# A change to a kernel

A Trainium2 kernel in raw Bass. Each change is traced through the code before it is run; then its result is given, and at the end why.

## The inputs

From the reference program:

~~~python
kernel_name = 'mk_flamingo_gated_d1_seqx_r4_1186a5'
~~~

The reference program's inputs, by name, type and shape:

~~~text
x: float32 [32, 256, 256]
ctx_2048: float32 [32, 77, 512]
g_xattn: float32 [1]
g_ffn: float32 [1]
L0_xattn_Wq: float32 [256, 1024]
L0_xattn_Wkv: float32 [512, 2048]
L0_xattn_null_kv: float32 [2, 64]
L0_xattn_Wout: float32 [1024, 256]
L0_xattn_ln_scale: float32 [256]
L0_xattn_ln_bias: float32 [256]
L0_ffn_Wr: float32 [256, 32]
L0_ffn_br: float32 [32]
L0_ffn_Wg_s: float32 [256, 128]
L0_ffn_bg_s: float32 [128]
L0_ffn_Wu_s: float32 [256, 128]
L0_ffn_bu_s: float32 [128]
L0_ffn_Wd_s: float32 [128, 256]
L0_ffn_bd_s: float32 [256]
L0_ffn_Wg: float32 [32, 256, 128]
L0_ffn_bg: float32 [32, 128]
L0_ffn_Wu: float32 [32, 256, 128]
L0_ffn_bu: float32 [32, 128]
L0_ffn_Wd: float32 [32, 128, 256]
L0_ffn_bd: float32 [32, 256]
~~~

## The kernel

This version passes the check below. Parts that the changes do not touch are left out, as marked.

~~~python
from contextlib import ExitStack
import concourse.bass as bass
from concourse import mybir
F32 = mybir.dt.float32
F32R = mybir.dt.float32r
I32 = mybir.dt.int32
U32 = mybir.dt.uint32
ACT = mybir.ActivationFunctionType
ALU = mybir.AluOpType
AX = mybir.AxisListType
P = 128
B, N, D = 32, 256, 256
# ... lines 13 to 18 left out
TT = N // P
DC, CC = D // P, CTX // P
T = B * N
SCALE = DH ** -0.5
LN_EPS, OUT_EPS = 1e-5, 1e-6
ROUTED, TOPK = 32, 8
I = 128
EW = 2 * DC * I + D
PACKED = EW + 2
LOWEST = -3.0e38
PAGE = 512
# ... lines 30 to 37 stand in the diff
DEPTH = 4
CG, CBLOCKS = 8, 2
CGROUPS = B // CG
# ... lines 41 to 44 left out
CRING = ["K00", "K01", "C4"] + [f"K0{i}" for i in range(2, PAIRS)] + [f"K1{i}" for i in range(PAIRS)] + [
# ... lines 46 to 54 left out
REAL = [n for n in RING if n[0] != "-"]
HI = [n for n in REAL if n not in ("O", "L", "R")]
# ... lines 57 to 63 stand in the diff
    if not isinstance(b, int):
# ... lines 65 to 72 left out
def split_product(eng, out, left, right, start=True, stop=True):
    eng.matmul(out, left[0], right[0], start=start, stop=False)
    eng.matmul(out, left[1], right[0], start=False, stop=False)
    return eng.matmul(out, left[0], right[1], start=False, stop=stop)
def routed(name, b):
    return (b - 2) * len(ROUTE) + ROUTE.index(name) + 1
def iterations(eng, step, after_first=None):
# ... lines 80 to 99 left out
def context_phase(nc, ctx, dram, wq, wo, blank):
    def sb(name, shape, dt=F32):
        return ctx.enter_context(nc.sbuf_tensor(name, shape, dt))
# ... lines 103 to 109 stand in the diff
    ctxT = [sb(f"ctxT_{s}", [P, CC, CROWS], F32R) for s in "hl"]
# ... lines 111 to 114 left out
    w_hi, w_lo, made = sem("w_hi"), sem("w_lo"), sem("made0")
# ... lines 116 to 119 left out
    blank_made, filled = sem("blank_made"), sem("filled")
# ... lines 121 to 148 left out
    with nc.Block() as block:
        @block.sync
        def _(sp):
            def load_rows(t, g):
                sp.dma_start(rows[0:size(t), t, :], ctx_rows[bass.ds(g * CROWS + t * P, size(t)), :]).then_inc(rows_loaded[t], 16)
            def load_piece(i):
# ... lines 155 to 167 stand in the diff
                load_piece(i)
            def step(g):
                for name in CRING:
                    if not made_in(name, g):
                        continue
                    if name[0] == "K" and name[2] == str(PAIRS - 1):
                        i = int(name[1])
                        sp.wait_ge(act_read, at(C_ACT, name, g))
                        sp.dma_start(keys_out[:, bass.ds(g * CG + i * CBATCHES, CBATCHES), :], keys[:, i, :, :]).then_inc(keys_stored[i], 16)
                    elif name[0] == "V" and name[2] == "1":
                        t = int(name[1])
                        sp.wait_ge(dve_read, at(C_DVE, name, g))
                        sp.dma_start(dram["values"][bass.ds(g * CROWS + t * P, size(t)), :], values[0:size(t), t, :]).then_inc(values_stored[t], 16)
                    elif name[0] == "C":
                        t = int(name[1])
                        ahead = 1 if name == "C4" else 2
                        if not isinstance(g, int) or g + ahead < CGROUPS:
                            sp.wait_ge(full, at(CRING, name, g))
                            load_rows(t, g + ahead)
            step(-1)
            for i in range(CC, len(pieces)):
                load_piece(i)
# ... lines 190 to 202 stand in the diff
                sp.wait_ge(keys_stored[i], 16 * CGROUPS)
        @block.gpsimd
        def _(pool):
            pool.memset(ident[:, :], 0.0).then_inc(made, 1)
# ... lines 207 to 217 stand in the diff
            def split_high(i):
# ... lines 219 to 221 left out
            def step(g):
                for name in C_ACT:
                    if not made_in(name, g):
                        skip()
                        continue
                    act.wait_ge(full, at(CRING, name, g))
                    ps = bank(name)
                    if name[0] == "K":
                        i, pair = int(name[1]), int(name[2])
                        if pair == 0 and not (isinstance(g, int) and g == 0):
                            act.wait_ge(keys_stored[i], 16 * g)
                        last = act.activation(keys[:, i, :, pair * M:(pair + 1) * M],
                                              ps[:, 0:CCOLS].rearrange("p (b m) -> p b m", m=M), ACT.Copy)
                    else:
                        t = int(name[1])
                        last = act.activation(ctxT[0][:, :, t * P:t * P + size(t)],
                                              ps[:, :].rearrange("p (c r) -> p c r", c=CC)[:, :, 0:size(t)], ACT.Copy)
                    signal(last)
                    if name == "C4" and isinstance(g, int) and g == 0:
                        for i in range(CC, 2 * CC):
                            split_high(i)
# ... lines 243 to 345 left out
def attention_phase(nc, ctx, dram, wq, wo, blank, opened_by, ahead):
    def sb(name, shape, dt=F32):
        return ctx.enter_context(nc.sbuf_tensor(name, shape, dt))
    def sem(name):
        return ctx.enter_context(nc.semaphore(name))
# ... lines 351 to 379 left out
    rows = [sb(f"rows{i}", [P, TT, ROW]) for i in range(2)]
# ... lines 381 to 384 left out
    before = sb("before", [P, P], F32R)
# ... lines 386 to 392 left out
    picked = sb("picked", [P, TT, ROUTED])
    top = sb("top", [P, TT, TOPK])
    without_top = sb("without_top", [P, TT, ROUTED])
    mask = sb("mask", [P, TT, ROUTED], F32R)
# ... lines 397 to 399 left out
    scaled_inv = sb("scaled_inv", [P, TT])
    ones = sb("ones", [P, ROUTED])
    cursor = sb("cursor", [P, ROUTED])
    page_end = sb("page_end", [P, ROUTED])
# ... lines 404 to 410 left out
    over = sb("over", [P, TT, ROUTED])
    over_shift = sb("over_shift", [P, TT, ROUTED])
    slot = sb("slot", [P, TT, ROUTED])
    key = sb("key", [P, TT, ROUTED])
    top_key = sb("top_key", [P, TT, TOPK])
# ... lines 416 to 421 stand in the diff
    const_loaded, null_k_loaded, zeroed, made = sem("const_loaded"), sem("null_k_loaded"), sem("zeroed"), sem("made")
# ... lines 423 to 428 left out
    weights_stored = [sem(f"weights_stored{i}") for i in range(2)]
    minus_mean_done, shift_done = sem("minus_mean_done"), sem("shift_done")
    route_made, routing_set, filled = (
        sem("route_made"), sem("routing_set"), sem("filled2"))
# ... lines 433 to 447 left out
    weight_tiles = dram["weights"].rearrange("(b t p) e -> b p t e", t=TT, p=P)
# ... lines 449 to 470 left out
    with nc.Block() as block:
        @block.sync
        def _(sp):
# ... lines 474 to 494 left out
            def load_ahead():
                for dst, name in zip(weight_views(ahead["shared"]), ("Wg_s", "Wu_s", "Wd_s")):
                    src = dram[name] if name == "Wd_s" else dram[name].rearrange("(c p) i -> p c i", p=P)
# ... lines 498 to 500 left out
                with nc.allow_non_contiguous_dma(reason="two columns of 128 elements"):
                    for i, name in enumerate(("bg_s", "bu_s")):
                        sp.dma_start(ahead["shared_bias"][:, i:i + 1], dram[name].unsqueeze(1)).then_inc(ahead_loaded, 16)
            def step(b, par, h):
                if isinstance(b, int) and b == B - 2:
# ... lines 506 to 515 stand in the diff
                if within(b, 0, B - 2):
                    sp.wait_ge(values_lo, b + 1)
                    load_values(b + 1)
                if within(b, 2, B + 1):
                    sp.wait_ge(ring_lo, nth(LO, "N2", b))
                    for cols, part in zip(x2_cols, x2T):
                        sp.dma_start(cols[:, :, bass.ds((b - 2) * N, N)], part[:, :, :].bitcast(F32)).then_inc(x2_stored, 16)
                if within(b, 1, B):
                    sp.wait_ge(summed, b)
                    sp.dma_start(x1_tiles[b - 1], x1[:, :, :]).then_inc(x1_stored, 16)
                if within(b, 0, B - 1):
                    sp.dma_start(x_res[:, :, :], x_tiles[b]).then_inc(res_loaded, 16)
                if within(b, -1, B - 3):
                    sp.wait_ge(keys_lo, b + 2)
# ... lines 530 to 536 stand in the diff
            for i in range(2):
                sp.wait_ge(weights_stored[i], 16 * (B // 2))
                sp.wait_ge(scattered[i], 16 * TT * TOPK * (B // 2))
            sp.wait_ge(ahead_loaded, 112)
        @block.gpsimd
        def _(pool):
# ... lines 543 to 549 left out
            def prepare():
# ... lines 551 to 557 left out
                pool.memset(ones[:, :], 1.0).then_inc(routing_set, 1)
                pool.memset(cursor[:, :], 0.0).then_inc(routing_set, 1)
                pool.memset(page_end[:, :], 0.0).then_inc(routing_set, 1)
# ... lines 561 to 567 stand in the diff
            def make_rstd(i, batch):
                pool.wait_ge(var_done[i], batch + 1)
                pool.tensor_tensor(var_eps[i][:, :], mean_var[i][:, :, 1], eps_col[i][:, :], ALU.add).then_inc(eps_done[i], 1)
# ... lines 571 to 577 left out
            def scatter(b, par, picks):
                if not within(b, 3, B + 2):
                    return
                for k in picks:
                    t, n = k // TOPK, k % TOPK
                    pool.indirect_dma_start(dram["pages"], bass.IndirectOffsetOnAxis(ap=index[1 - par][:, t, n:n + 1].bitcast(U32), axis=0),
                                            rows[1 - par][:, t, :], None).then_inc(scattered[1 - par], 16)
            def step(b, par, h):
# ... lines 586 to 592 stand in the diff
                    scatter(b, par, range(0, 3))
                    normalise(0, b)
                    scatter(b, par, range(3, 6))
# ... lines 596 to 714 left out
        def _(dve):
# ... lines 716 to 756 left out
            def route(gap, b, par, h):
# ... lines 758 to 781 left out
                    dve.tensor_tensor(placed[:, :, :], bank("R")[:, 0:TT * ROUTED].rearrange("p (t e) -> p t e", t=TT),
                                      each_tile(cursor), ALU.add).then_inc(route_made, 1)
                    dve.tensor_tensor(next_end[:, :], bank("R")[:, TT * ROUTED:(TT + 1) * ROUTED], cursor[:, :],
                                      ALU.add).then_inc(route_made, 1)
# ... lines 786 to 818 left out
                elif gap == "T3b":
                    dve.wait_ge(route_made, routed("pages", b))
                    dve.scalar_tensor_tensor(out=key[:, :, :], in0=slot[:, :, :], scalar=1.0, in1=mask[:, :, :].bitcast(F32),
# ... lines 822 to 841 stand in the diff
                dve.wait_ge(ring_hi, nth(HI, name, b))
                for src, dst in destinations(name):
# ... lines 844 to 1002 left out
            def step(b, par, h):
                here = within(b, 0, B - 1)
                if here:
                    similarity(0, b)
                    similarity(1, b)
                for name in RING:
                    if within(b, -1, B + 1):
                        output(name, b, par)
                    if name == "T0a" and here:
                        similarity(2, b)
                        similarity(3, b)
            iterations(pe, step)
def expert_phase(nc, ctx, dram, opened_by, ahead):
    def sb(name, shape, dt=F32):
        return ctx.enter_context(nc.sbuf_tensor(name, shape, dt))
    def sem(name):
        return ctx.enter_context(nc.semaphore(name))
# ... lines 1020 to 1022 left out
    expert_no = sb("expert_no", [P, ROUTED])
# ... lines 1024 to 1028 left out
    owner_all = sb("owner_all", [P, PAGES], I32)
    owner = sb("owner", [P, PAGES])
    xin = [sb(f"xin{i}", [P, PQ, ROW]) for i in range(DEPTH)]
# ... lines 1032 to 1034 left out
    denseT = [[sb(f"dense{i}_{s}", [ROUTED + 1, PAGE], F32R) for s in "hl"] for i in range(DEPTH)]
    act_gate = [sb(f"act_gate{i}", [P, PAGE]) for i in range(2)]
# ... lines 1037 to 1046 stand in the diff
    made, table_set, owner_found, owner_stored, owner_loaded, owner_ready = (
        sem(n) for n in ("made2", "table_set", "owner_found", "owner_stored", "owner_loaded", "owner_ready"))
    gate_placed, hit_made = sem("gate_placed"), sem("hit_made")
    rows_loaded = [sem(f"rows_loaded{i}") for i in range(DEPTH)]
    w_loaded = [sem(f"w2_loaded{i}") for i in range(DEPTH)]
    xT_loaded = [sem(f"xT_loaded{i}") for i in range(2)]
# ... lines 1053 to 1071 stand in the diff
        if not isinstance(turn, int):
            return True
        return 0 <= DEPTH * turn + s + k < ROUNDS
    def is_dense(turn):
        return isinstance(turn, int) and turn < first_turn
    def number(turn, s):
        return DEPTH * turn + s
    def page_of(turn, s):
        return DEPTH * (turn - first_turn) + s
    def rounds(eng, step):
# ... lines 1082 to 1098 stand in the diff
            def load(turn, s):
                n = number(turn, s)
# ... lines 1101 to 1120 left out
                sp.dma_start(w_raw[s][:, :], dram["experts"][bass.ds(e, 1), :, :].rearrange("a p f -> p (a f)")).then_inc(w_loaded[s], 16)
# ... lines 1122 to 1129 stand in the diff
                        store_sums(*back)
                if exists(turn, s, 3):
                    ahead_of = moved_by(turn, s, 3)
                    if isinstance(turn, int) and DEPTH * turn + s + 3 == DENSE:
                        sp.wait_ge(owner_loaded, 32)
                    load(*ahead_of)
# ... lines 1136 to 1138 left out
            with nc.allow_non_contiguous_dma(reason="two columns of elements"):
                sp.dma_start(dram["owners"][0:P, :], owner_int[:, 0:1]).then_inc(owner_stored, 16)
                sp.dma_start(dram["owners"][P:PAGES, :], owner_int[0:PAGES - P, 1:2]).then_inc(owner_stored, 16)
            sp.wait_ge(owner_stored, 32)
# ... lines 1143 to 1167 stand in the diff
            pool.wait_ge(made, 1)
            pool.affine_select(out=ident[:, :], in_=ident[:, :], compare_op=ALU.not_equal, fill=1.0, base=0,
                               pattern=[[-1, P]], channel_multiplier=1).then_inc(made, 1)
            pool.iota(expert_no[:, :], [[1, ROUTED]], base=0, channel_multiplier=0, allow_small_or_imprecise_dtypes=True).then_inc(table_set, 1)
# ... lines 1172 to 1188 stand in the diff
                for s in range(DEPTH):
                    step(turn, s)
        @block.scalar
        def _(act):
# ... lines 1193 to 1203 left out
            def w_high(turn, s):
                act.wait_ge(w_loaded[s], weights_count(turn))
                if not (isinstance(turn, int) and turn == first_turn):
                    act.wait_ge(down_full, 2 * (number(turn, s) - DEPTH + 1))
# ... lines 1208 to 1223 stand in the diff
                if exists(turn, s, -2) and not is_dense(moved_by(turn, s, -2)[0]):
                    evict(*moved_by(turn, s, -2))
                if not exists(turn, s, 0):
                    return
                if exists(turn, s, 1) and not is_dense(moved_by(turn, s, 1)[0]):
                    w_high(*moved_by(turn, s, 1))
                act.wait_ge(gate_full, n + 1)
                if not (isinstance(n, int) and n < 2):
                    act.wait_ge(hidden_ready, n - 1)
                bias = shared_bias[:, 0:1] if is_dense(turn) else w_raw[s][:, EW:EW + 1]
                act.activation(act_gate[s % 2][:, :], gu[s % 2][0][:, :], ACT.Silu, bias=bias).then_inc(silu_done, 1)
                act.wait_ge(hidden_ready, n + 1)
                if not (isinstance(n, int) and n < 2):
                    act.wait_ge(down_full, 2 * (n - 1))
                act.activation(hid[s % 2][0][:, :], hidden[s % 2][:, :], ACT.Copy).then_inc(hid_hi, 1)
# ... lines 1239 to 1243 left out
        def _(dve):
# ... lines 1245 to 1257 left out
                dve.tensor_tensor(w_split[s][1][:, :], w_raw[s][:, 0:EW], w_split[s][0][:, :].bitcast(F32), ALU.subtract).then_inc(w_lo, 1)
# ... lines 1259 to 1306 stand in the diff
                bias = shared_bias[:, 1:2] if is_dense(turn) else w_raw[s][:, EW + 1:EW + 2]
                dve.scalar_tensor_tensor(out=hidden[s % 2][:, :], in0=gu[s % 2][1][:, :], scalar=bias, in1=act_gate[s % 2][:, :],
# ... lines 1309 to 1314 stand in the diff
            x_low(0, 0)
# ... lines 1316 to 1327 left out
                dve.tensor_copy(owner_int[:, i:i + 1], owner_sum[:, i:i + 1]).then_inc(owner_found, 1)
# ... lines 1329 to 1337 stand in the diff
                m = number(turn, s)
# ... lines 1339 to 1366 left out
            def down(turn, s):
# ... lines 1368 to 1376 stand in the diff
                w = shared_split if is_dense(turn) else w_split[s]
                for q in range(PQ):
# ... lines 1379 to 1381 left out
                    if is_dense(turn):
                        last = split_product(pe, yps[:, q, :], [t[:, cols] for t in denseT[s]], [b[:, :] for b in down_bias],
# ... lines 1384 to 1390 stand in the diff
                    gate_up(turn, s)
                if exists(turn, s, -1):
                    down(*moved_by(turn, s, -1))
# ... lines 1394 to 1397 left out
            step(turns, 0)
def layer(nc, dram):
# ... lines 1400 to 1406 stand in the diff
                 "shared_bias": sb("shared_bias", [P, 2]),
                 "down_bias_rows": sb("down_bias_rows", [ROUTED + 1, D]),
# ... lines 1409 to 1414 stand in the diff
                context_phase(nc, ctx, dram, wq, wo, blank)
# ... lines 1416 to 1422 left out
def kernel(**inputs):
# ... lines 1424 to 1427 left out
    arrays, dram = {}, {}
# ... lines 1429 to 1433 left out
    for name, array in arrays.items():
        dram[name[3:]] = nc.dram_tensor(name, array.shape, F32, kind="ExternalInput").ap()
    dram["out"] = nc.dram_tensor("out_dram", (B, N, D), F32, kind="ExternalOutput").ap()
    dram["keys"] = nc.dram_tensor("keys_dram", (B, P, PAIRS * M), F32, kind="Internal").ap()
    dram["values"] = nc.dram_tensor("values_dram", (B * M, INNER), F32, kind="Internal").ap()
    dram["x1"] = nc.dram_tensor("x1_dram", (T, D), F32, kind="Internal").ap()
    for part in "hl":
# ... lines 1441 to 1448 stand in the diff
~~~

## The check

Each version is built for the chip and then run in the instruction-level simulator with its race detector on. The run must end, and the outputs must be finite and agree with the reference within bounds. A version can fail by a data race, a semaphore race, a deadlock, NaN or inf, wrong values, a read of memory that it has not written, or a refusal by the build. The simulator fills memory that was never written with NaN and refuses most reads of bytes that still belong to an earlier tile.

## Change 1, to the kernel above

~~~diff
--- before.py
+++ after.py
@@ -30,8 +30,10 @@
 PQ = PAGE // P
 PAGES = T * TOPK // PAGE + ROUTED
 W_AT, ID_AT, ROW = D, D + ROUTED, 304
-TRASH = T
-FILL = 4
+UNCHOSEN = 1.0e30
+TRASH = T * TOPK
+FILL, KINDS = 4, 2
+PARTS = TRASH + KINDS * PAGE * ROUTED
 FIRST_FILLS = (ROUTED + FILL + FILL) // FILL
 DENSE = T // PAGE
 ROUNDS = DENSE + PAGES
@@ -57,7 +59,7 @@
 LO = [n for n in REAL if n not in ("O", "L", "R")]
 ROUTE = ["biased", "logits", "top", "without_top", "mask", "placed", "next_end", "divisor", "opened", "affinity", "over",
          "page", "picked", "moved", "total", "shift", "total_safe", "over_shift", "total_inv", "cursor", "grown",
-         "slot", "scaled_inv", "page_end", "pages", "key", "weight", "owner", "top_key", "index", "numbered", "number"]
+         "slot", "scaled_inv", "page_end", "pages", "key", "weight", "unchosen", "owner", "marked", "top_key", "index", "numbered", "number"]
 def runs(name, b):
     if name[0] == "-":
         return False
@@ -103,7 +105,7 @@
     def sem(name):
         return ctx.enter_context(nc.semaphore(name))
     ident = sb("ident0", [P, P])
-    blank_id = sb("blank_id", [P, PQ])
+    blank_id = sb("blank_id", [P, KINDS, PQ])
     wkv = [sb(f"wkv_{s}", [P, CC, 2 * INNER], F32R) for s in "hl"]
     stage = [sb(f"stage{i}", [P, PIECE]) for i in range(STAGES)]
     rows = sb("ctx_rows", [P, CTILES, CTX])
@@ -155,13 +157,10 @@
                 if i >= STAGES:
                     sp.wait_ge(w_lo, i - STAGES + 1)
                 sp.dma_start(staged(i), pieces[i][0]).then_inc(w_loaded[i % STAGES], 16)
-            def fill_pages(first, pages):
-                rows = dram["pages"][first * PAGE:(first + pages) * PAGE, :].rearrange("(a p q) f -> p a q f", p=P, q=PQ)
-                sp.dma_start(rows, blank[:, :, :].unsqueeze(1).broadcast_to([P, pages, PQ, ROW])).then_inc(filled, 16)
-            def clear_sums(i, block):
-                rows = dram[f"sums{i}"][block * PAGE:(block + 1) * PAGE, :].rearrange("(p q) f -> p q f", q=PQ)
-                with nc.allow_non_contiguous_dma(reason="rows of 1 KB"):
-                    sp.dma_start(rows, blank[:, :, 0:D]).then_inc(filled, 16)
+            def fill_pages(first):
+                for j in range(first, first + FILL, KINDS):
+                    rows = dram["pages"][j * PAGE:(j + KINDS) * PAGE, :].rearrange("(i p q) f -> p i q f", i=KINDS, p=P, q=PQ)
+                    sp.dma_start(rows, blank[:, :, :, :]).then_inc(filled, 16)
             for t in range(CTILES):
                 load_rows(t, 0)
             for i in range(CC):
@@ -190,13 +189,9 @@
             sp.wait_ge(blank_made, 2)
             for g in range(CGROUPS):
                 for i in range(g, FIRST_FILLS, CGROUPS):
-                    fill_pages(i * FILL, FILL)
-                for i in range(g, DENSE, CGROUPS):
-                    clear_sums(1, i)
+                    fill_pages(i * FILL)
                 step(g)
-            for i in range(2):
-                clear_sums(i, DENSE)
-            sp.wait_ge(filled, 16 * (FIRST_FILLS + DENSE + 2))
+            sp.wait_ge(filled, 16 * (FILL // KINDS) * FIRST_FILLS)
             for t in range(CTILES):
                 sp.wait_ge(values_stored[t], 16 * CGROUPS)
             for i in range(CBLOCKS):
@@ -207,11 +202,11 @@
             pool.wait_ge(made, 1)
             pool.affine_select(out=ident[:, :], in_=ident[:, :], compare_op=ALU.not_equal, fill=1.0, base=0,
                                pattern=[[-1, P]], channel_multiplier=1).then_inc(made, 1)
-            pool.memset(blank[:, :, :], 0.0).then_inc(made, 1)
-            pool.iota(blank_id[:, :], [[1, PQ]], base=TRASH, channel_multiplier=PQ, allow_small_or_imprecise_dtypes=True).then_inc(blank_made, 1)
+            pool.memset(blank[:, :, :, :], 0.0).then_inc(made, 1)
+            pool.iota(blank_id[:, :, :], [[ROUTED * PAGE, KINDS], [ROUTED, PQ]], base=TRASH, channel_multiplier=PQ * ROUTED, allow_small_or_imprecise_dtypes=True).then_inc(blank_made, 1)
             pool.wait_ge(made, 3)
             pool.wait_ge(blank_made, 1)
-            pool.tensor_copy(blank[:, :, ID_AT:ID_AT + 1].bitcast(I32), blank_id[:, :].unsqueeze(2)).then_inc(blank_made, 1)
+            pool.tensor_copy(blank[:, :, :, ID_AT], blank_id[:, :, :]).then_inc(blank_made, 1)
         @block.scalar
         def _(act):
             skip, signal = counted(C_ACT, act_read)
@@ -416,6 +411,8 @@
     grown = sb("grown", [P, ROUTED])
     index = [sb(f"index{i}", [P, TT, TOPK], I32) for i in range(2)]
     number = sb("number", [P, TT])
+    unchosen = sb("unchosen", [P, TT, ROUTED])
+    weight = [sb(f"weight{i}", [P, TT, ROUTED]) for i in range(2)]
     pT = [sb(f"pT_{s}", [J, PAIRS, N], F32R) for s in "hl"]
     sim = [ctx.enter_context(nc.psum_tensor(f"sim{i}", [P, 2, 512], F32)) for i in range(2)]
     ring = [ctx.enter_context(nc.psum_tensor(f"ring{i}", [P, 512], F32)) for i in range(NBANK)]
@@ -506,10 +503,10 @@
                     load_ahead()
                 if within(b, 0, PAGES // FILL - FIRST_FILLS - 1):
                     if within(b, 1, B):
-                        sp.wait_ge(filled, 16 * b)
-                    blank_rows = dram["pages"][bass.ds((FIRST_FILLS + b) * (FILL * PAGE), FILL * PAGE), :]
-                    sp.dma_start(blank_rows.rearrange("(a p q) f -> p a q f", p=P, q=PQ),
-                                 blank[:, :, :].unsqueeze(1).broadcast_to([P, FILL, PQ, ROW])).then_inc(filled, 16)
+                        sp.wait_ge(filled, 16 * (FILL // KINDS) * b)
+                    for i in range(0, FILL, KINDS):
+                        blank_rows = dram["pages"][bass.ds((FIRST_FILLS + b) * (FILL * PAGE) + i * PAGE, KINDS * PAGE), :]
+                        sp.dma_start(blank_rows.rearrange("(i p q) f -> p i q f", i=KINDS, p=P, q=PQ), blank[:, :, :, :]).then_inc(filled, 16)
                 if within(b, -1, B - 3):
                     sp.wait_ge(applied[0], b + 2)
                     sp.dma_start(x_in[:, :, :], x_tiles[b + 2]).then_inc(x_loaded, 16)
@@ -530,7 +527,7 @@
                     load_keys(b + 2)
                 if within(b, 2, B + 1):
                     sp.wait_ge(route_made, routed("weight", b))
-                    sp.dma_start(weight_tiles[b - 2], rows[par][:, :, W_AT:ID_AT]).then_inc(weights_stored[par], 16)
+                    sp.dma_start(weight_tiles[b - 2], weight[par][:, :, :]).then_inc(weights_stored[par], 16)
             iterations(sp, step)
             sp.wait_ge(x1_stored, 16 * B)
             sp.wait_ge(x2_stored, 32 * B)
@@ -561,7 +558,7 @@
                 pool.memset(last_page[:, :], -1.0).then_inc(routing_set, 1)
                 for r in rows:
                     pool.memset(r[:, :, W_AT:ROW], 0.0).then_inc(routing_set, 1)
-                pool.iota(number[:, :], [[P, TT]], base=0, channel_multiplier=1, allow_small_or_imprecise_dtypes=True).then_inc(routing_set, 1)
+                pool.iota(number[:, :], [[P * TOPK, TT]], base=0, channel_multiplier=TOPK, allow_small_or_imprecise_dtypes=True).then_inc(routing_set, 1)
                 for t in (keys[:, :, :], *(v[:, :, :].bitcast(F32) for v in vv)):
                     last = pool.memset(t, 0.0)
                 last.then_inc(zeroed, 1)
@@ -586,7 +583,7 @@
                 if within(b, 3, B + 2):
                     pool.wait_ge(route_made, routed("number", b - 1))
                     if within(b, 4, B + 1):
-                        pool.wait_ge(filled, 16 * (b - 3))
+                        pool.wait_ge(filled, 16 * (FILL // KINDS) * (b - 3))
                 if within(b, 0, B - 1):
                     pool.wait_ge(values_hi, b + 1)
                     pool.tensor_tensor(value_part(1), values_by_head, value_part(0).bitcast(F32), ALU.subtract).then_inc(values_lo, 1)
@@ -822,20 +819,22 @@
                                              op0=ALU.add, op1=ALU.mult).then_inc(route_made, 1)
                     if within(b, 4, B + 1):
                         dve.wait_ge(weights_stored[par], 16 * (h - 1))
-                    dve.tensor_tensor(rows[par][:, :, W_AT:ID_AT], picked[:, :, :],
+                    dve.tensor_tensor(weight[par][:, :, :], picked[:, :, :],
                                       scaled_inv[:, :].unsqueeze(2).broadcast_to([P, TT, ROUTED]), ALU.mult).then_inc(route_made, 1)
+                    dve.tensor_scalar(unchosen[:, :, :], mask[:, :, :].bitcast(F32), 0.0, UNCHOSEN, ALU.is_equal, ALU.mult).then_inc(route_made, 1)
                 elif gap == "Q3":
-                    dve.wait_ge(route_made, routed("weight", b))
+                    dve.wait_ge(route_made, routed("unchosen", b))
                     dve.scalar_tensor_tensor(out=opened_by[:, bass.ds((b - 2) * ROUTED, ROUTED)], in0=page[:, :], scalar=1.0,
                                              in1=opened[:, :], op0=ALU.add, op1=ALU.mult).then_inc(route_made, 1)
+                    dve.tensor_tensor(rows[par][:, :, W_AT:ID_AT], weight[par][:, :, :], unchosen[:, :, :], ALU.add).then_inc(route_made, 1)
                     for t in range(TT):
                         last = dve.max(top_key[:, t, :], key[:, t, :])
                     last.then_inc(route_made, 1)
                 elif gap == "PV1a":
                     dve.wait_ge(route_made, routed("top_key", b))
                     dve.tensor_scalar(index[par][:, :, :], top_key[:, :, :], -1.0, None, ALU.add).then_inc(route_made, 1)
-                    dve.tensor_copy(rows[par][:, :, ID_AT].bitcast(I32), number[:, :]).then_inc(route_made, 1)
-                    dve.tensor_scalar(number[:, :], number[:, :], float(N), None, ALU.add).then_inc(route_made, 1)
+                    dve.tensor_copy(rows[par][:, :, ID_AT], number[:, :]).then_inc(route_made, 1)
+                    dve.tensor_scalar(number[:, :], number[:, :], float(N * TOPK), None, ALU.add).then_inc(route_made, 1)
             def low(name, b):
                 if not runs(name, b):
                     return skip()
@@ -1037,10 +1036,12 @@
     hidden = [sb(f"hidden{i}", [P, PAGE]) for i in range(2)]
     hid = [[sb(f"hid{i}_{s}", [P, PAGE], F32R) for s in "hl"] for i in range(2)]
     y = [sb(f"y{i}", [P, PQ, D]) for i in range(DEPTH)]
-    pick = sb("pick", [P, PQ, ROUTED])
-    row_weight = [sb(f"row_weight{i}", [P, PQ]) for i in range(DEPTH)]
+    earlier = sb("earlier", [P, ROUTED])
+    pick = sb("pick", [P, 2, PQ, ROUTED])
+    row_facts = [sb(f"row_facts{i}", [P, 2, PQ]) for i in range(DEPTH)]
     row_no = [sb(f"row_no{i}", [P, PQ], I32) for i in range(DEPTH)]
-    other = [sb(f"other{i}", [P, PQ, D]) for i in range(DEPTH)]
+    parts = [sb(f"parts{i}", [P, TOPK + 1, D]) for i in range(TT)]
+    out_rows = [sb(f"out_rows{i}", [P, D]) for i in range(TT)]
     xps = ctx.enter_context(nc.psum_tensor("xps", [P, DC, PAGE], F32))
     gu = [[ctx.enter_context(nc.psum_tensor(f"{n}{i}", [P, PAGE], F32)) for n in ("gate_ps", "up_ps")] for i in range(2)]
     yps = ctx.enter_context(nc.psum_tensor("yps", [P, PQ, D], F32))
@@ -1053,19 +1054,24 @@
     x_full, x_hi, x_lo, w_hi, w_lo = (sem(n) for n in ("x_full", "x_hi", "x_lo", "w2_hi", "w2_lo"))
     gate_full, up_full, silu_done, hidden_ready, hid_hi, hid_lo, down_full = (
         sem(n) for n in ("gate_full", "up_full", "silu_done", "hidden_ready", "hid_hi", "hid_lo", "down_full"))
-    act_out, dve_out, picked, row_ready = sem("act_out"), sem("dve_out"), sem("picked"), sem("row_ready")
+    act_out, dve_out, row_ready = sem("act_out"), sem("dve_out"), sem("row_ready")
+    earlier_made, picked, facts_made = sem("earlier_made"), sem("picked"), sem("facts_made")
     sums_stored = [sem(f"sums_stored{i}") for i in range(DEPTH)]
-    added = [sem(f"added{i}") for i in range(2)]
-    halves_loaded = [sem(f"halves_loaded{i}") for i in range(DEPTH)]
-    out_ready = sem("out_ready")
-    out_stored = [sem(f"out_stored{i}") for i in range(DEPTH)]
+    stored = [sem(f"stored{i}") for i in range(DEPTH)]
+    parts_loaded = [sem(f"parts_loaded{i}") for i in range(TT)]
+    combined = [sem(f"combined{i}") for i in range(TT)]
+    out_stored = [sem(f"out_stored{i}") for i in range(TT)]
     x2_cols = [dram[f"x2T_{s}"].rearrange("c p n -> p c n") for s in "hl"]
     x1_tiles = dram["x1"].rearrange("(n q p) d -> n p q d", q=PQ, p=P)
     weight_tiles = dram["weights"].rearrange("(n q p) e -> n p q e", q=PQ, p=P)
     page_rows = dram["pages"].rearrange("(n p q) f -> n p q f", q=PQ, p=P)
-    dense_sums = dram["sums0"][0:T, :].rearrange("(n q p) d -> n p q d", q=PQ, p=P)
+    dense_tiles = dram["dense"].rearrange("(n q p) d -> n p q d", q=PQ, p=P)
+    part_tiles = dram["parts"][0:TRASH, :].rearrange("(b t p k) d -> b t p k d", t=TT, p=P, k=TOPK)
+    dense_rows = dram["dense"].rearrange("(b t p) d -> b t p d", t=TT, p=P)
+    out_tiles = dram["out"].rearrange("b (t p) d -> b t p d", t=TT, p=P)
     first_turn = DENSE // DEPTH
     turns = ROUNDS // DEPTH
+    LAG = first_turn + ROUTED // DEPTH + 2
     def moved_by(turn, s, k):
         return turn + (s + k) // DEPTH, (s + k) % DEPTH
     def exists(turn, s, k):
@@ -1082,17 +1088,20 @@
         for turn in range(first_turn + 1):
             for s in range(DEPTH):
                 step(turn, s)
-        with eng.Fori(first_turn + 1, turns - 1) as turn:
+        with eng.Fori(first_turn + 1, LAG) as turn:
             for s in range(DEPTH):
                 step(turn, s)
+        with eng.Fori(LAG, turns - 1) as turn:
+            for s in range(DEPTH):
+                step(turn, s, turn - LAG)
         for s in range(DEPTH):
-            step(turns - 1, s)
+            step(turns - 1, s, turns - 1 - LAG)
     def rows_count(turn):
         return 32 * (turn + 1) if is_dense(turn) else 32 * first_turn + 16 * (turn - first_turn + 1)
     def weights_count(turn):
         return 16 * (turn - first_turn + 1)
-    def added_count(turn, s):
-        return 16 * PQ * (2 * (turn - first_turn) + s // 2 + 1)
+    def stored_count(turn):
+        return 16 * PQ * (turn - first_turn + 1)
     with nc.Block() as block:
         @block.sync
         def _(sp):
@@ -1122,8 +1131,23 @@
             def store_sums(turn, s):
                 n = number(turn, s)
                 sp.wait_ge(dve_out, n + 1)
-                sp.dma_start(dense_sums[n], y[s][:, :, :]).then_inc(sums_stored[s], 16)
-            def step(turn, s):
+                sp.dma_start(dense_tiles[n], y[s][:, :, :]).then_inc(sums_stored[s], 16)
+            def load_parts(batch, t, last_turn):
+                if not (isinstance(batch, int) and batch == 0):
+                    sp.wait_ge(combined[t], batch)
+                if t == 0:
+                    for i in range(DEPTH):
+                        sp.wait_ge(stored[i], stored_count(last_turn))
+                sp.dma_start(parts[t][:, 0:TOPK, :], part_tiles[batch, t]).then_inc(parts_loaded[t], 16)
+                sp.dma_start(parts[t][:, TOPK, :], dense_rows[batch, t]).then_inc(parts_loaded[t], 16)
+            def store_out(batch, t):
+                sp.wait_ge(combined[t], batch + 1)
+                sp.dma_start(out_tiles[batch, t], out_rows[t][:, :]).then_inc(out_stored[t], 16)
+            def step(turn, s, batch=None):
+                if batch is not None and s % 2 == 0:
+                    load_parts(batch, s // 2, turn - 2)
+                if batch is not None and s % 2 == 1:
+                    store_out(batch, s // 2)
                 if exists(turn, s, -2):
                     back = moved_by(turn, s, -2)
                     if is_dense(back[0]):
@@ -1143,25 +1167,13 @@
             sp.dma_start(owner_row[:, :], dram["owners"].rearrange("j a -> a j")).then_inc(owner_loaded, 16)
             sp.dma_start(owner_all[:, :], dram["owners"].rearrange("j a -> a j").broadcast_to([P, PAGES])).then_inc(owner_loaded, 16)
             rounds(sp, step)
-            chunks = T // PAGE
-            whole = [dram[f"sums{i}"][0:T, :].rearrange("(n p q) d -> n p q d", q=PQ, p=P) for i in range(2)]
-            out = dram["out"].rearrange("b (a p q) d -> (b a p q) d", p=1, q=1).rearrange("(n p q) d -> n p q d", q=PQ, p=P)
-            def load_halves(i):
-                if i >= DEPTH:
-                    sp.wait_ge(out_stored[i % DEPTH], 16 * (i // DEPTH))
-                for part, src in zip((y, other), whole):
-                    sp.dma_start(part[i % DEPTH][:, :, :], src[i]).then_inc(halves_loaded[i % DEPTH], 16)
-            for i in range(2):
-                sp.wait_ge(added[i], 16 * PQ * (PAGES // 2))
-            for i in range(DEPTH):
-                load_halves(i)
-            for i in range(chunks):
-                sp.wait_ge(out_ready, i + 1)
-                sp.dma_start(out[i], y[i % DEPTH][:, :, :]).then_inc(out_stored[i % DEPTH], 16)
-                if i + DEPTH < chunks:
-                    load_halves(i + DEPTH)
-            for i in range(DEPTH):
-                sp.wait_ge(out_stored[i], 16 * (chunks // DEPTH))
+            for batch in range(turns - LAG, B):
+                for t in range(TT):
+                    load_parts(batch, t, turns - 1)
+                for t in range(TT):
+                    store_out(batch, t)
+            for t in range(TT):
+                sp.wait_ge(out_stored[t], 16 * B)
         @block.gpsimd
         def _(pool):
             pool.memset(ident[:, :], 0.0).then_inc(made, 1)
@@ -1172,17 +1184,15 @@
             pool.iota(page_no[:, :], [[P, 2]], base=1, channel_multiplier=1, allow_small_or_imprecise_dtypes=True).then_inc(table_set, 1)
             def scatter(turn, s):
                 n = number(turn, s)
-                pool.wait_ge(dve_out, n + 1)
                 pool.wait_ge(act_out, n - DENSE + 1)
-                if isinstance(turn, int) and turn == first_turn and s < 2:
-                    for i in range(DEPTH):
-                        pool.wait_ge(sums_stored[i], 16 * first_turn)
-                else:
-                    pool.wait_ge(added[s % 2], added_count(*moved_by(turn, s, -2)))
+                pool.wait_ge(row_ready, n - DENSE + 1)
+                if n >= DENSE + KINDS:
+                    before = moved_by(turn, s, -KINDS)
+                    pool.wait_ge(stored[before[1]], stored_count(before[0]))
                 for q in range(PQ):
-                    pool.indirect_dma_start(dram[f"sums{s % 2}"], bass.IndirectOffsetOnAxis(ap=row_no[s][:, q:q + 1].bitcast(U32), axis=0),
-                                            y[s][:, q, :], None, compute_op=ALU.add).then_inc(added[s % 2], 16)
-            def step(turn, s):
+                    pool.indirect_dma_start(dram["parts"], bass.IndirectOffsetOnAxis(ap=row_no[s][:, q:q + 1].bitcast(U32), axis=0),
+                                            y[s][:, q, :], None).then_inc(stored[s], 16)
+            def step(turn, s, batch=None):
                 if not is_dense(turn):
                     scatter(turn, s)
             for turn in range(turns):
@@ -1208,16 +1218,17 @@
                 act.activation(w_split[s][0][:, :], w_raw[s][:, 0:EW], ACT.Copy).then_inc(w_hi, 1)
             def evict(turn, s):
                 m = number(turn, s)
-                act.wait_ge(down_full, 2 * m + 1)
                 act.wait_ge(row_ready, m - DENSE + 1)
                 if isinstance(turn, int) and turn == first_turn:
                     act.wait_ge(sums_stored[s], 16 * first_turn)
                 else:
-                    act.wait_ge(added[s % 2], added_count(turn - 1, s))
-                for q in range(PQ // 2):
-                    last = act.activation(y[s][:, q, :], yps[:, q, :], ACT.Copy, scale=row_weight[s][:, q:q + 1])
+                    act.wait_ge(stored[s], stored_count(turn - 1))
+                for q in range(PQ):
+                    if q % 2 == 0:
+                        act.wait_ge(down_full, 2 * m + 1 + q // 2)
+                    last = act.activation(y[s][:, q, :], yps[:, q, :], ACT.Copy, scale=row_facts[s][:, 0, q:q + 1])
                 last.then_inc(act_out, 1)
-            def step(turn, s):
+            def step(turn, s, batch=None):
                 n = number(turn, s)
                 if exists(turn, s, 1):
                     x_high(*moved_by(turn, s, 1))
@@ -1259,48 +1270,49 @@
             def evict(turn, s):
                 m = number(turn, s)
                 dve.wait_ge(down_full, 2 * (m + 1))
-                if is_dense(turn):
-                    if turn > 0:
-                        dve.wait_ge(sums_stored[s], 16 * turn)
-                    for a in range(0, PQ, 2):
-                        last = dve.tensor_tensor(y[s][:, a:a + 2, :], yps[:, a:a + 2, :], xin[s][:, a:a + 2, 0:D], ALU.add)
-                    last.then_inc(dve_out, 1)
-                    return
-                if isinstance(turn, int) and turn == first_turn:
-                    dve.wait_ge(sums_stored[s], 16 * first_turn)
-                else:
-                    dve.wait_ge(added[s % 2], added_count(turn - 1, s))
-                dve.wait_ge(row_ready, m - DENSE + 1)
-                for q in range(PQ // 2, PQ):
-                    last = dve.tensor_scalar(y[s][:, q, :], yps[:, q, :], row_weight[s][:, q:q + 1], None, ALU.mult)
+                if turn > 0:
+                    dve.wait_ge(sums_stored[s], 16 * turn)
+                for a in range(0, PQ, 2):
+                    last = dve.tensor_tensor(y[s][:, a:a + 2, :], yps[:, a:a + 2, :], xin[s][:, a:a + 2, 0:D], ALU.add)
                 last.then_inc(dve_out, 1)
             def weigh(turn, s):
                 j = page_of(turn, s)
+                expert = owner[:, bass.ds(j, 1)]
+                weights = xin[s][:, :, W_AT:ID_AT]
+                dve.tensor_scalar(earlier[:, :], expert_no[:, :], expert, None, ALU.is_lt).then_inc(earlier_made, 1)
                 dve.wait_ge(rows_loaded[s], rows_count(turn))
-                if isinstance(turn, int) and turn == first_turn:
-                    if s == 0:
-                        dve.wait_ge(owner_loaded, 32)
-                        dve.tensor_copy(owner[:, :], owner_all[:, :]).then_inc(owner_ready, 1)
-                        dve.wait_ge(owner_ready, 1)
-                else:
-                    dve.wait_ge(added[s % 2], added_count(turn - 1, s))
-                dve.scalar_tensor_tensor(out=pick[:, :, :], in0=expert_no[:, :].unsqueeze(1).broadcast_to([P, PQ, ROUTED]),
-                                         scalar=owner[:, bass.ds(j, 1)], in1=xin[s][:, :, W_AT:ID_AT],
-                                         op0=ALU.is_equal, op1=ALU.mult).then_inc(picked, 1)
-                dve.tensor_copy(row_no[s][:, :], xin[s][:, :, ID_AT].bitcast(I32))
+                dve.scalar_tensor_tensor(out=pick[:, 0, :, :], in0=expert_no[:, :].unsqueeze(1).broadcast_to([P, PQ, ROUTED]),
+                                         scalar=expert, in1=weights, op0=ALU.is_equal, op1=ALU.mult)
+                dve.wait_ge(earlier_made, j + 1)
+                dve.scalar_tensor_tensor(out=pick[:, 1, :, :], in0=weights, scalar=UNCHOSEN / 2,
+                                         in1=earlier[:, :].unsqueeze(1).broadcast_to([P, PQ, ROUTED]),
+                                         op0=ALU.is_lt, op1=ALU.mult).then_inc(picked, 1)
                 dve.wait_ge(picked, j + 1)
-                dve.tensor_reduce(row_weight[s][:, :], pick[:, :, :], AX.X, ALU.add).then_inc(row_ready, 1)
-            def step(turn, s):
+                dve.tensor_reduce(row_facts[s][:, :, :], pick[:, :, :, :], AX.X, ALU.add).then_inc(facts_made, 1)
+                if not (isinstance(turn, int) and turn == first_turn):
+                    dve.wait_ge(stored[s], stored_count(turn - 1))
+                dve.wait_ge(facts_made, j + 1)
+                dve.tensor_tensor(row_no[s][:, :], xin[s][:, :, ID_AT], row_facts[s][:, 1, :], ALU.add).then_inc(row_ready, 1)
+            def combine(batch, t):
+                dve.wait_ge(parts_loaded[t], 32 * (batch + 1))
+                if not (isinstance(batch, int) and batch == 0):
+                    dve.wait_ge(out_stored[t], 16 * batch)
+                dve.tensor_reduce(out_rows[t][:, :], parts[t][:, :, :].rearrange("p k d -> p d k"), AX.X, ALU.add).then_inc(combined[t], 1)
+            def step(turn, s, batch=None):
                 n = number(turn, s)
                 if exists(turn, s, 1):
                     x_low(*moved_by(turn, s, 1))
-                if exists(turn, s, -2):
+                if exists(turn, s, -2) and is_dense(moved_by(turn, s, -2)[0]):
                     evict(*moved_by(turn, s, -2))
                 if not exists(turn, s, 0):
                     return
                 if exists(turn, s, 1) and not is_dense(moved_by(turn, s, 1)[0]):
                     w_low(*moved_by(turn, s, 1))
                 if not is_dense(turn):
+                    if isinstance(turn, int) and turn == first_turn and s == 0:
+                        dve.wait_ge(owner_loaded, 32)
+                        dve.tensor_copy(owner[:, :], owner_all[:, :]).then_inc(owner_ready, 1)
+                        dve.wait_ge(owner_ready, 1)
                     weigh(turn, s)
                 dve.wait_ge(silu_done, n + 1)
                 dve.wait_ge(up_full, n + 1)
@@ -1309,6 +1321,8 @@
                                          op0=ALU.add, op1=ALU.mult).then_inc(hidden_ready, 1)
                 dve.wait_ge(hid_hi, n + 1)
                 dve.tensor_tensor(hid[s % 2][1][:, :], hidden[s % 2][:, :], hid[s % 2][0][:, :].bitcast(F32), ALU.subtract).then_inc(hid_lo, 1)
+                if batch is not None and s % 2 == 1:
+                    combine(batch, s // 2)
             for x in xin:
                 last = dve.tensor_copy(x[:, :, ID_AT:ID_AT + 1], gate[:, :].unsqueeze(1).broadcast_to([P, PQ, 1]))
             last.then_inc(gate_placed, 1)
@@ -1329,9 +1343,9 @@
             rounds(dve, step)
             for s in range(2):
                 step(turns, s)
-            for i in range(T // PAGE):
-                dve.wait_ge(halves_loaded[i % DEPTH], 32 * (i // DEPTH + 1))
-                dve.tensor_tensor(y[i % DEPTH][:, :, :], y[i % DEPTH][:, :, :], other[i % DEPTH][:, :, :], ALU.add).then_inc(out_ready, 1)
+            for batch in range(turns - LAG, B):
+                for t in range(TT):
+                    combine(batch, t)
         @block.tensor
         def _(pe):
             def turn_rows(turn, s):
@@ -1368,9 +1382,9 @@
                 m = number(turn, s)
                 pe.wait_ge(hid_lo, m + 1)
                 if not (isinstance(m, int) and m == 0):
-                    pe.wait_ge(dve_out, m)
-                    before = moved_by(turn, s, -1)
-                    if not is_dense(before[0]):
+                    if is_dense(moved_by(turn, s, -1)[0]):
+                        pe.wait_ge(dve_out, m)
+                    else:
                         pe.wait_ge(act_out, m - DENSE)
                 if is_dense(turn):
                     pe.wait_ge(x_lo, DC * (m + 1))
@@ -1384,7 +1398,7 @@
                                              start=False, stop=True)
                     if q % 2 == 1:
                         last.then_inc(down_full, 1)
-            def step(turn, s):
+            def step(turn, s, batch=None):
                 if exists(turn, s, 1):
                     turn_rows(*moved_by(turn, s, 1))
                 if exists(turn, s, 0):
@@ -1400,7 +1414,6 @@
     with ExitStack() as across:
         def sb(name, shape, dt=F32):
             return across.enter_context(nc.sbuf_tensor(name, shape, dt))
-        blank = sb("blank", [P, PQ, ROW])
         opened_by = sb("opened_by", [P, B * ROUTED])
         ahead = {"shared": sb("shared", [P, EW]),
                  "shared_split": [sb(f"shared_{s}", [P, EW], F32R) for s in "hl"],
@@ -1409,6 +1422,7 @@
                  "down_bias": [sb(f"down_bias_{s}", [ROUTED + 1, D], F32R) for s in "hl"],
                  "gate": sb("gate_ffn", [P, 1])}
         with ExitStack() as weights:
+            blank = weights.enter_context(nc.sbuf_tensor("blank", [P, KINDS, PQ, ROW], F32))
             wq = [weights.enter_context(nc.sbuf_tensor(f"wq_{s}", [P, DC, INNER], F32R)) for s in "hl"]
             wo = [weights.enter_context(nc.sbuf_tensor(f"wo_{s}", [P, PAIRS, D], F32R)) for s in "hl"]
             with ExitStack() as ctx:
@@ -1441,8 +1455,8 @@
         dram[f"x2T_{part}"] = nc.dram_tensor(f"x2T_{part}_dram", (DC, P, T), F32, kind="Internal").ap()
     dram["weights"] = nc.dram_tensor("weights_dram", (T, ROUTED), F32, kind="Internal").ap()
     dram["pages"] = nc.dram_tensor("pages_dram", (PAGES * PAGE, ROW), F32, kind="Internal").ap()
-    for i in range(2):
-        dram[f"sums{i}"] = nc.dram_tensor(f"sums{i}_dram", (T + PAGE, D), F32, kind="Internal").ap()
+    dram["dense"] = nc.dram_tensor("dense_dram", (T, D), F32, kind="Internal").ap()
+    dram["parts"] = nc.dram_tensor("parts_dram", (PARTS, D), F32, kind="Internal").ap()
     dram["owners"] = nc.dram_tensor("owners_dram", (PAGES, 1), I32, kind="Internal").ap()
     layer(nc, dram)
     return run_bass_kernel_spmd(nc, [arrays], core_ids=[0]).results[0]["out_dram"]
~~~

### Trace

1. The hunks in order.
- Constants: adds `UNCHOSEN`, `KINDS`, `PARTS`; `TRASH` = T*TOPK.
- `ROUTE` gains "unchosen" and "marked".
- Context phase: `blank_id` and `blank` get a KINDS dim; `fill_pages` makes two DMAs per four pages; `clear_sums` goes; `filled` target changes; ID is stored as float.
- Attention: new `unchosen`, `weight[2]`; fills, `filled` counts, weight store, `number`, route gaps T3b, Q3, PV1a.
- Expert buffers: `earlier`, `pick`, `row_facts`, `parts`, `out_rows`; `other` and `row_weight` go.
- Semaphores: `stored`, `parts_loaded`, `combined`, `earlier_made`, `facts_made`; `added`, `halves_loaded`, `out_ready` go.
- `rounds` splits at `LAG` and passes `batch`.
- SP: `load_parts`, `store_out`, tail. Pool: `scatter` is a plain write. ACT: evicts all four q. DVE: dense eviction only, `weigh`, `combine`. PE: wait in `down`.
- `blank` moves to the `weights` stack; DRAM `dense` and `parts` replace `sums0/1`.

2. Numbers: T=8192, PAGES=128+32=160, DENSE=16, ROUNDS=176, turns=44, first_turn=4, LAG=4+8+2=14. TRASH=65536, PARTS=65536+2*512*32=98304.

3. Blank ids. The iota gives 65536 + kind*16384 + p*128 + q*32. A blank row has zero weights, all below UNCHOSEN/2, so `row_facts[:,1]` counts experts below the owner, 0 to 31 for a valid owner. Maximum: 65536+16384+16256+96+31 = 98303, the last row. Could an unopened page have owner 32? The lines making the owner are left out; the printed load indexes `dram["experts"][bass.ds(e, 1)...]`, which needs a valid expert. All values are below 2^24, and the Trainium skill says VectorE is exact there.

4. Real ids. `number` is (t*128+p)*8, plus 2048 per batch. Chosen columns hold their weight, the others `weight + 1e30`. `is_lt` against 5e29 times `earlier` counts chosen experts before the owner: rank 0..7. With eight chosen, each token fills its eight part rows once. The first `pick` half zeroes other columns: 0*1e30 = 0, finite.

5. Can two scatters write one DRAM row unordered? Trash rows of the same owner, row and kind can repeat. Page parity equals s%2, and fills place kind 0 on even pages. `scatter` waits `stored[before[1]]` for round n-2; n=18 waits `stored[0]` >= 64. Same-kind pages form a chain, other-kind pages have disjoint trash, and real rows are unique. Pool's loop is plain Python, so `if n >= DENSE + KINDS` is a static test. Closed.

6. `filled`. Context issues 10*2 DMAs and waits 320. Attention issues two per b for b=0..29, each pair after `filled` >= 32*b. Pool waits 32*(b-3), so a wait cannot be met by a later pair: that pair starts only when the former is complete. At b=33 it waits 960, all 60 DMAs, so `blank` is no longer read when its space is released. Pages filled: 40+120=160.

7. Routing order. Code order is key, weight, unchosen, then owner, marked, top_key, then index, numbered, number: it matches `ROUTE`. Q3 waits "unchosen", which lies after weight and key. The store reads `weight[par]` after "weight"; its next overwrite waits `weights_stored[par]`. The write into `rows` moves later within the same DVE stream, and the scatter waits "number". Does the row buffer's reuse wait still stand before it? That wait is in left-out lines, but the new write comes after the old write's place, so whatever covered it covers this one.

8. `weigh`. `earlier` is waited on by `earlier_made` >= j+1, both `pick` halves by `picked`, `row_facts` by `facts_made`. Suspicion: `row_facts[s]` is rewritten before the wait on `stored[s]`, while ACT read it as a scale in the previous turn. For round n, ACT evicted n-4 in its step n-2, before that step's `hid_hi`. DVE waited `hid_hi` >= n in step n-1. ACT is strict FIFO in the skill, so the reads are over. `row_no`, read by the DMA, is rewritten only after `stored[s]` >= stored_count(turn-1). `row_ready` now follows the last read of `xin`.

9. DVE lost its eviction of routed rounds, and with it a `down_full` wait. Who guards `hid[..][1]` against PE's `down(n-2)`? DVE waits `hid_hi` >= n+1; ACT, before that copy, waits `down_full` >= 2*(n-1). For `w_split[s][1]`, `w_high` waits `down_full` up to round n-3; the low part reads the high part, which ACT makes after that. The head of `w_low` is left out, but its operand needs that order.

10. PSUM. `yps` takes two banks, q=0,1 and q=2,3. ACT waits 2m+1 for the first and 2m+2 for the second, so it reads a bank PE has left. PE's `down(16)` waits `dve_out` >= 16, as dense round 15 was evicted by DVE. `down(17)` waits `act_out` >= 1. In the Fori, `is_dense` is False, giving `act_out` >= m-16. Counts agree.

11. `stored`. Each round adds 4*16 on `stored[s]`. ACT's `evict(turn,s)` waits stored_count(turn-1) before `act_out`, and the next scatter needs that `act_out`; increments of two turns do not mix.

12. Is LAG enough? After batch b at most 4(b+1)+32 pages are open, so indices end at 4(b+9)-1, turn 4+b+8 = b+12. `load_parts(batch, t, turn - 2)` at turn b+14 waits for turn b+12 on all four. At b=0: 64*9 on each. `dense` landed earlier: ACT at turn 4 waited every `sums_stored[s]` >= 64, then `act_out`, scatter, `stored`. Concurrent scatters of turns b+13 and b+14 touch other rows.

13. Deadlock? At SP step (14,0) round 58 is already issued. `stored` for turn 12 needs ACT's evict of (12,3) in step (13,1), which needs only earlier loads. `store_out` at (14,1) waits DVE's combine at the end of step (14,1), needing rows and weights of round 58, issued at (13,3). Middle trip, batch 15: `combined` >= 15, `parts_loaded` >= 32*16, `out_stored` >= 240. The Fori ends at turn 42; static turn 43 does batch 29; the tail does 30 and 31, waiting stored_count(43). Two DMAs per slot sum to 32, and the next pair needs `combined`. Closed.

14. A remaining doubt: lines 1101 to 1120 of `load` are left out. `dve_out` now stops at 16, so an unseen wait on it for more than 16 would stall; nothing printed shows one.

15. Space and legality. Expert phase: +18432 parts, +2048 out_rows, +512 pick, +128 earlier, +64 facts, -16384 other, -4864 blank: -64 bytes. Attention grows by 4864+256+512 = 5632 bytes; that total cannot be formed. New ALU operands are SBUF fp32; the int32 output is written to SBUF. `combine` reduces along the free dim. Fill DMAs keep partitions in dim 0.

16. Weighing. No printed line yields a fault. The riskiest new access is the read of `parts` beside running scatters, closed by `sp.wait_ge(stored[i], stored_count(last_turn))` with the page bound of step 12. Left over are the unseen head of `load` and the attention space. A pass is forecast.

Verdict before the run: it passes the check (chance of passing: 80 in 100).

### Result

The version passed the check.

## Why change 1 passed

A near version failed with a data race:

~~~text
RaceCondition: Single-core race (core 0)
WRITE(parts_dram) without proper synchronization with prior op WRITE(parts_dram) that updates stored1 to 2320, but this WRITE only waited on stored1 >= 2304. Both are SDMA packets (numbered per (queue, engine) ring, over the whole run, in the order their producers registered them): prior is packet #1092 on SWDGE queue 0 (qPoolDynamic) engine 0; current is packet #1096 on SWDGE queue 0 (qPoolDynamic) engine 0: same ring (engine 0), but no packet from #1092 up to (not including) #1096 carries DMB or WB, and a bit on the later packet itself orders nothing before it. Remedy: DMB or WB on the earli [cut]
[cut]
~~~

From that version to this one (the hunks that bear on the fault; 5 others are left out):

~~~diff
--- before.py
+++ after.py
@@ -33,6 +33,6 @@
 UNCHOSEN = 1.0e30
 TRASH = T * TOPK
-PARTS = TRASH + PAGE * ROUTED
-FILL = 4
+FILL, KINDS = 4, 2
+PARTS = TRASH + KINDS * PAGE * ROUTED
 FIRST_FILLS = (ROUTED + FILL + FILL) // FILL
 DENSE = T // PAGE
@@ -106,5 +106,5 @@
         return ctx.enter_context(nc.semaphore(name))
     ident = sb("ident0", [P, P])
-    blank_id = sb("blank_id", [P, PQ])
+    blank_id = sb("blank_id", [P, KINDS, PQ])
     wkv = [sb(f"wkv_{s}", [P, CC, 2 * INNER], F32R) for s in "hl"]
     stage = [sb(f"stage{i}", [P, PIECE]) for i in range(STAGES)]
@@ -158,7 +158,8 @@
                     sp.wait_ge(w_lo, i - STAGES + 1)
                 sp.dma_start(staged(i), pieces[i][0]).then_inc(w_loaded[i % STAGES], 16)
-            def fill_pages(first, pages):
-                rows = dram["pages"][first * PAGE:(first + pages) * PAGE, :].rearrange("(a p q) f -> p a q f", p=P, q=PQ)
-                sp.dma_start(rows, blank[:, :, :].unsqueeze(1).broadcast_to([P, pages, PQ, ROW])).then_inc(filled, 16)
+            def fill_pages(first):
+                for j in range(first, first + FILL, KINDS):
+                    rows = dram["pages"][j * PAGE:(j + KINDS) * PAGE, :].rearrange("(i p q) f -> p i q f", i=KINDS, p=P, q=PQ)
+                    sp.dma_start(rows, blank[:, :, :, :]).then_inc(filled, 16)
             for t in range(CTILES):
                 load_rows(t, 0)
@@ -202,9 +203,9 @@
             pool.affine_select(out=ident[:, :], in_=ident[:, :], compare_op=ALU.not_equal, fill=1.0, base=0,
                                pattern=[[-1, P]], channel_multiplier=1).then_inc(made, 1)
-            pool.memset(blank[:, :, :], 0.0).then_inc(made, 1)
-            pool.iota(blank_id[:, :], [[ROUTED, PQ]], base=TRASH, channel_multiplier=PQ * ROUTED, allow_small_or_imprecise_dtypes=True).then_inc(blank_made, 1)
+            pool.memset(blank[:, :, :, :], 0.0).then_inc(made, 1)
+            pool.iota(blank_id[:, :, :], [[ROUTED * PAGE, KINDS], [ROUTED, PQ]], base=TRASH, channel_multiplier=PQ * ROUTED, allow_small_or_imprecise_dtypes=True).then_inc(blank_made, 1)
             pool.wait_ge(made, 3)
             pool.wait_ge(blank_made, 1)
-            pool.tensor_copy(blank[:, :, ID_AT:ID_AT + 1], blank_id[:, :].unsqueeze(2)).then_inc(blank_made, 1)
+            pool.tensor_copy(blank[:, :, :, ID_AT], blank_id[:, :, :]).then_inc(blank_made, 1)
         @block.scalar
         def _(act):
@@ -503,8 +504,8 @@
                 if within(b, 0, PAGES // FILL - FIRST_FILLS - 1):
                     if within(b, 1, B):
-                        sp.wait_ge(filled, 16 * b)
-                    blank_rows = dram["pages"][bass.ds((FIRST_FILLS + b) * (FILL * PAGE), FILL * PAGE), :]
-                    sp.dma_start(blank_rows.rearrange("(a p q) f -> p a q f", p=P, q=PQ),
-                                 blank[:, :, :].unsqueeze(1).broadcast_to([P, FILL, PQ, ROW])).then_inc(filled, 16)
+                        sp.wait_ge(filled, 16 * (FILL // KINDS) * b)
+                    for i in range(0, FILL, KINDS):
+                        blank_rows = dram["pages"][bass.ds((FIRST_FILLS + b) * (FILL * PAGE) + i * PAGE, KINDS * PAGE), :]
+                        sp.dma_start(blank_rows.rearrange("(i p q) f -> p i q f", i=KINDS, p=P, q=PQ), blank[:, :, :, :]).then_inc(filled, 16)
                 if within(b, -1, B - 3):
                     sp.wait_ge(applied[0], b + 2)
@@ -1186,4 +1187,7 @@
                 pool.wait_ge(act_out, n - DENSE + 1)
                 pool.wait_ge(row_ready, n - DENSE + 1)
+                if n >= DENSE + KINDS:
+                    before = moved_by(turn, s, -KINDS)
+                    pool.wait_ge(stored[before[1]], stored_count(before[0]))
                 for q in range(PQ):
                     pool.indirect_dma_start(dram["parts"], bass.IndirectOffsetOnAxis(ap=row_no[s][:, q:q + 1].bitcast(U32), axis=0),
~~~

The riskiest place is the plain scatter into `parts`, where blank rows of different pages can name one trash row. `TRASH + KINDS * PAGE * ROUTED` and the iota step `[ROUTED * PAGE, KINDS]` give even and odd pages disjoint trash. Pool then waits `stored[before[1]]` for round n-2 before issuing round n, so pages of one kind form a completed chain. Real rows differ by token and rank.

The near version had one trash region and no such wait. Its message has a prior write taking `stored1` to 2320 = 36*64+16: the first scatter of turn 40, s=1, page 145. The later write had waited only for 2304, turn 39. The message does not name the later instruction; likely it is the first scatter of page 146, four DMAs on, with the same owner and therefore the same trash rows. Here those pages have kinds 1 and 0, and page 147 waits for page 145.

The deciding rule is in the message and in the Trainium skill's DMA page, which agree: sharing a ring does not by itself order two writes; a wait on the completion semaphore does. The colliding rows lie past `TRASH`, which `part_tiles` never reads, so the near fault would probably leave outputs alone on a chip (not run).

The trace in hindsight. The forecast was right. Step 5 decided it: kinds split by page parity plus the `stored` wait on round n-2 close exactly the collision of the near version; step 3 supplied the bound 98303. The sums recounted include the maximum index, LAG 14, the `filled` counts 320 and 960 (20 and 60 DMAs), and the -64 and +5632 bytes. Steps 3, 7, 9 and 14 leaned partly on left-out lines: the owner's range, the reuse of `rows`, the head of `w_low` and the head of `load`. The pass settles, for the simulator, the doubts of steps 14 and 15, no stall and enough space, and the owner range for this input.

To carry over. When an accumulating scatter becomes plain writes to private rows, check the padding rows too: find which writes can name the same dump row, and require disjoint rows or a completion wait between them, since sharing a DMA ring does not by itself order their writes.
